# A change to a kernel

A Trainium2 kernel in raw Bass. Each change is traced through the code before it is run; then its result is given, and at the end why.

## The inputs

From the reference program:

~~~python
kernel_name = 'mk_gnn_preln_d2_gnn_r32_376f50'
~~~

The reference program's inputs, by name, type and shape:

~~~text
x: float32 [50000, 128]
src: int32 [25000]
dst: int32 [25000]
edge_attr_64: float32 [25000, 64]
L0_gnn_W_embed: float32 [128, 128]
L0_gnn_a_src: float32 [4, 32]
L0_gnn_a_dst: float32 [4, 32]
L0_gnn_W_lin: float32 [128, 128]
L0_gnn_bias: float32 [128]
L1_gnn_W1: float32 [320, 128]
L1_gnn_b1: float32 [128]
L1_gnn_W2: float32 [128, 128]
L1_gnn_b2: float32 [128]
L1_gnn_Wa: float32 [64, 1]
L1_gnn_ba: float32 [1]
~~~

## The kernel

This version passes the check below. Parts that the changes do not touch are left out, as marked.

~~~python
from contextlib import ExitStack
import concourse.bass as bass
from concourse import mybir
F32 = mybir.dt.float32
BF16 = mybir.dt.bfloat16
I32 = mybir.dt.int32
U8 = mybir.dt.uint8
ALU = mybir.AluOpType
ACT = mybir.ActivationFunctionType
AX_X = mybir.AxisListType.X
P = 128
D = 128
# ... lines 13 to 15 left out
ROWS = 8
NODES_PER_IT = P * ROWS
# ... lines 18 to 20 left out
def gnn_program(nc, x, src, dst, bond, w_embed, a_src, a_dst, w_lin, bias0, w1, b1, w2, b2, wa, ba, out):
    N = x.shape[0]
    E = src.shape[0]
    BOND = bond.shape[1]
    COLS = -(-E // P)
    COLS += -COLS % COLS_PER_IT
    ITS = COLS // COLS_PER_IT
    FULL = E // COLS
    TAIL = E - FULL * COLS
    LAST = FULL
    assert FULL == P - 1 and 0 < TAIL < COLS and ITS % 2 == 1
    assert ITS == -(-N // NODES_PER_IT) and (NODES_PER_IT * ITS - N) % ROWS == 0
    PAD = N + P - 1
    def node0(it):
        return N - NODES_PER_IT if isinstance(it, int) and it == ITS - 1 else NODES_PER_IT * it
    def past(k):
        return not isinstance(k, int) or k > 0
    ROWS_OUT = N + 4 * P
    W = 2 * D
    halves = out.rearrange("n (s d) -> (n s) d", s=2)
    bonds2 = nc.dram_tensor("bond_rows", (2 * P * COLS, BOND), F32, kind="Internal").ap()
    bonds = bonds2[0:P * COLS, :]
# ... lines 43 to 49 stand in the diff
            return ctx.enter_context(nc.sbuf_tensor(name, shape, dt))
        def sem(name):
            return ctx.enter_context(nc.semaphore(name))
        ps = [ctx.enter_context(nc.psum_tensor(f"bank{i}", [P, 512], F32)) for i in range(8)]
        G4 = COLS_PER_IT
        HW = D + HEADS
        H = sb("H", [P, COLS * HW])
        H3 = H[:, :].rearrange("p (j w) -> p j w", w=HW)
        Z = H3[:, :, D:HW]
        BD = sb("BD", [P, COLS * BOND])
        XE = sb("XE", [P, 2, COLS_PER_IT, 2, D])
        XN = sb("XN", [P, 2, ROWS, D])
        R = sb("R", [P, 16, D])
        TS = sb("TS", [P, 2, 512])
        O = sb("O", [P, 2, ROWS, D])
        BS = sb("BS", [P, 2, COLS_PER_IT, D])
        key0i = BD[:, 0:COLS].bitcast(I32)
        key1i = BD[:, COLS:2 * COLS].bitcast(I32)
# ... lines 68 to 74 left out
        Rw = R[:, :, :].rearrange("p t d -> p (t d)")
# ... lines 76 to 91 left out
        ones = BD[:, 12032:12032 + P]
# ... lines 93 to 97 left out
        w2s = BD[:, 12288:12288 + D]
        abr = BD[:, 11776:11776 + 2 * D].rearrange("p (k d) -> p k d", k=2)
        zeros = BD[:, 11520:11520 + 2 * D]
        wabr = BD[:, 12416:12416 + BOND]
        babr = sb("babr", [P, 1])
        b1c = sb("b1c", [P, 1])
        brow, rest = (BD[0:3, 8704 + n * 2 * D:8704 + (n + 1) * 2 * D].rearrange("p (n d) -> p n d", n=2) for n in range(2))
        high, mid = (BD[0:3, 9216 + n * D:9216 + (n + 1) * D].bitcast(BF16).rearrange("p (n d) -> p n d", n=2) for n in range(2))
        b3 = sb("b3", [3, 2, 512], BF16)
        on3 = sb("on3", [3, P], BF16)
        LN = 24
        st = sb("st", [P, 4, LN // 2, 6])
        std = sb("std", [P, 4, LN])
        rstd = sb("rstd", [P, 4, LN])
        nmr = sb("nmr", [P, 4, LN])
# ... lines 113 to 115 left out
        count = BD[:, 512:512 + (2 * NCH + 1) * COLS].rearrange("p (n j) -> p n j", j=COLS)
        hit = BD[:, 2304:2304 + CH * COLS]
        lane = BD[:, 10240:10240 + COLS]
        left = BD[:, 10496:10496 + COLS]
        rank = BD[:, 10752:10752 + COLS].bitcast(I32)
        pairs = BD[:, 11008:11008 + 2 * COLS].bitcast(I32).rearrange("p (j s) -> p j s", s=2)
        falls = BD[:, 9760:9760 + COLS]
        rank1 = sb("rank1", [P, 1], I32)
        pair1 = sb("pair1", [P, 2], I32)
        unsorted = sb("unsorted", [P, 1], I32)
        down = sb("down", [P, 1])
        Nf = XN[:, :, :, :].rearrange("p u r d -> p (u r d)")
        Xf = XE[:, :, :, :, :].rearrange("p u c s d -> p (u c s d)")
        Of = O[:, :, :, :].rearrange("p u r d -> p (u r d)")
        Bf = BS[:, :, :, :].rearrange("p u c d -> p (u c d)")
        hend, emask, rsrc, bond1 = *(Bf[:, n * COLS:(n + 1) * COLS] for n in range(3)), Bf[:, 920:920 + BOND]
        sidx = Bf[:, 3 * COLS:4 * COLS].bitcast(I32)
        breaks = Bf[:, 4 * COLS:5 * COLS + 1]
        pen, penn = breaks[:, 0:COLS], breaks[:, 1:COLS + 1]
        def col(j):
# ... lines 136 to 142 stand in the diff
        def edge(it, g):
            return G4 * (it - AHEAD) + g
        def edge_gathers(pool, it, landed, first=False):
            for c in range(G4):
# ... lines 147 to 158 stand in the diff
            eng.dma_start(idx0[:, s, :], bass.AP(tensor=keys.tensor, offset=0, ap=[[COLS, P], [1, G4]])).then_inc(ld_first, 16)
        ix_known, ix_again, ld_again = sem("ix_known"), sem("ix_again"), sem("ld_again")
        pads_set, tri_init, consts, zeroed, wchain = (sem(n) for n in (
            "pads_set", "tri_init", "consts", "zeroed", "wchain"))
        (checked, summed, order_known, ld_all, ranks_ready, rank_copied, rank_go, ranked_out, ld_ranked, lanes_set, counted) = (
            sem(n) for n in ("checked", "summed", "order_known", "ld_all", "ranks_ready", "rank_copied", "rank_go", "ranked_out",
                             "ld_ranked", "lanes_set", "counted"))
        dummy_rows, b_parts = sem("dummy_rows"), sem("b_parts")
        bond_tail, bond_rows, bond_zero, ld_unranked = (sem(n) for n in ("bond_tail", "bond_rows", "bond_zero", "ld_unranked"))
        def setup_sync(sp):
            load_first(sp, 0, src)
            sp.wait_ge(pads_set, 3)
            for t, a in ((key0i, dst), (key1i, src)):
                sp.dma_start(t[0:SPLIT, :], a[0:SPLIT * COLS].rearrange("(p j) -> p j", j=COLS)).then_inc(ld_idx, 16)
                sp.dma_start(t[SPLIT:FULL, :], a[SPLIT * COLS:FULL * COLS].rearrange("(p j) -> p j", j=COLS)).then_inc(ld_idx, 16)
# ... lines 174 to 182 left out
            with sp.If(flag > 0):
                sp.dma_start(H[:, 0:E].bitcast(I32), dst.rearrange("(o e) -> o e", o=1).to_broadcast([P, E])).then_inc(ld_all, 16)
# ... lines 185 to 193 left out
        def setup_scalar(act):
# ... lines 195 to 201 left out
            act.dma_start(brow[:, 0, :], bias0.rearrange("(o c) -> o c", o=1).to_broadcast([3, D])).then_inc(ld_bias, 16)
            act.dma_start(brow[:, 1, :], b2.rearrange("(o c) -> o c", o=1).to_broadcast([3, D])).then_inc(ld_bias, 16)
            act.dma_start(wes[:, 0:D], w_embed).then_inc(ld_w, 16)
            act.dma_start(wls[:, 0:D], w_lin).then_inc(ld_w, 16)
            act.dma_start(abr[:, 0, :], a_src.rearrange("(o h) d -> o (h d)", o=1).to_broadcast([P, D])).then_inc(ld_w, 16)
            act.dma_start(abr[:, 1, :], a_dst.rearrange("(o h) d -> o (h d)", o=1).to_broadcast([P, D])).then_inc(ld_w, 16)
# ... lines 208 to 211 left out
            act.dma_start(wabr[:, :], wa.rearrange("c o -> o c").to_broadcast([P, BOND])).then_inc(ld_w, 16)
            act.dma_start(babr[:, :], ba.rearrange("(o c) -> o c", o=1).to_broadcast([P, 1])).then_inc(ld_w, 16)
            with nc.allow_non_contiguous_dma(reason="a bias per partition"):
                act.dma_start(b1c[:, :], b1.rearrange("(p o) -> p o", o=1)).then_inc(ld_w, 16)
        def setup_gpsimd(pool):
# ... lines 217 to 231 left out
            with pool.If(pool.value_load(unsorted[0:1, 0:1]) > 0):
# ... lines 233 to 236 left out
                with pool.Fori(0, COLS) as j:
                    nc.gpsimd.tensor_copy(rank1[:, :], rank[:, bass.ds(j, 1)]).then_inc(rank_copied, 1)
                    nc.gpsimd.tensor_copy(pair1[:, :], pairs[:, bass.ds(j, 1), :].rearrange("p o s -> p (o s)")).then_inc(rank_copied, 1)
                    nc.gpsimd.tensor_copy(bond1[:, :], H[:, bass.ds(j * BOND, BOND)]).then_inc(rank_copied, 1)
                    pool.wait_ge(rank_copied, 3 * j + 3)
                    pool.sem_inc(rank_go, 1)
                    pool.indirect_dma_start(ranked, bass.IndirectOffsetOnAxis(rank1[:, 0:1], 0), pair1[:, :], None,
                                            bounds_check=lim, oob_is_err=True).then_inc(ranked_out, 16)
                    pool.indirect_dma_start(bonds, bass.IndirectOffsetOnAxis(rank1[:, 0:1], 0), bond1[:, :], None,
# ... lines 246 to 256 left out
        def setup_vector(dve):
# ... lines 258 to 269 left out
            nc.vector.memset(st[:, :, :, :], 0.0)
# ... lines 271 to 284 left out
            link(nc.vector.tensor_tensor(rest, brow, high, ALU.subtract))
            link(nc.vector.tensor_copy(mid, rest))
            nc.vector.tensor_scalar(brow, high, ident[0:3, 0:1], None, ALU.mult)
            link(nc.vector.tensor_tensor(rest, rest, mid, ALU.subtract))
            link(nc.vector.scalar_tensor_tensor(brow, mid, ident[0:3, 1:2], brow, ALU.mult, ALU.add))
            for layer in range(2):
                c = 3 + layer
                nc.vector.scalar_tensor_tensor(b3[:, layer, 0:c * D].rearrange("p (c d) -> p c d", d=D),
                                               rest[:, layer, :].unsqueeze(1).to_broadcast([3, c, D]), ident[0:3, 2:3],
                                               brow[:, layer, :].unsqueeze(1).to_broadcast([3, c, D]), ALU.mult, ALU.add
# ... lines 295 to 298 left out
            with dve.If(dve.value_load(unsorted[0:1, 0:1]) > 0):
# ... lines 300 to 311 left out
                with dve.Fori(0, COLS) as j:
                    k = key0[:, bass.ds(j, 1)]
# ... lines 314 to 319 left out
                    for c in range(NCH):
                        keys = H[:, c * CH * COLS:(c + 1) * CH * COLS]
                        before = ltri[:, P + c * CH:P + (c + 1) * CH].rearrange("p (q o) -> p q o", o=1).to_broadcast([P, CH, COLS])
                        chain_j(nc.vector.scalar_tensor_tensor(hit, keys, k, ltri[:, 0:1].to_broadcast([P, CH * COLS]),
                                                               ALU.is_lt, ALU.mult, accum_out=count[:, c, bass.ds(j, 1)]))
                        chain_j(nc.vector.scalar_tensor_tensor(hit3, keys.rearrange("p (q j) -> p q j", j=COLS), k, before,
                                                               ALU.is_equal, ALU.mult, accum_out=count[:, NCH + c, bass.ds(j, 1)]))
                    chain_j(nc.vector.tensor_scalar(left, lane, lane[:, bass.ds(j, 1)], None, ALU.is_lt))
                    chain_j(nc.vector.scalar_tensor_tensor(hit[:, 0:COLS], key0[:, :], k, left, ALU.is_equal, ALU.mult,
                                                           accum_out=count[:, 2 * NCH, bass.ds(j, 1)]))
# ... lines 330 to 346 left out
        stc = st[:, 0, :, :]
        st3 = st[:, :, :, :].rearrange("p u t (s m) -> p u (t s) m", s=2)
        sa, var = (Nf[:, n * 16:(n + 1) * 16].rearrange("p (u t) -> p u t", u=2) for n in range(2))
        sm, sc = Nf[:, 32:40], Nf[:, 40:48]
        def mean_of(slot):
            return st3[:, slot, :, 1]
        def spread_of(slot):
            return st3[:, slot, :, 2]
        def stats(tile_ap, t):
            return nc.vector.bn_stats(stc[:, t, :], tile_ap)
        def moments(link, par, lo, hi, done):
            link(nc.vector.tensor_tensor(sm[:, lo:hi], stc[:, lo:hi, 1], stc[:, lo:hi, 4], ALU.subtract))
            nc.vector.tensor_tensor(sa[:, par, lo:hi], stc[:, lo:hi, 1], stc[:, lo:hi, 4], ALU.add)
            nc.vector.tensor_tensor(sc[:, lo:hi], stc[:, lo:hi, 2], stc[:, lo:hi, 5], ALU.add)
            link(nc.vector.tensor_tensor(sm[:, lo:hi], sm[:, lo:hi], sm[:, lo:hi], ALU.mult))
            nc.vector.scalar_tensor_tensor(var[:, par, lo:hi], sm[:, lo:hi], D / 4.0, sc[:, lo:hi], ALU.mult, ALU.add).then_inc(done, 1)
        def scales(link, par, lo, hi, done):
            link(nc.vector.reciprocal(rstd[:, par, lo:hi], std[:, par, lo:hi]))
            nc.vector.scalar_tensor_tensor(nmr[:, par, lo:hi], sa[:, par, lo:hi], -0.5, rstd[:, par, lo:hi],
                                           ALU.mult, ALU.mult).then_inc(done, 1)
        def root(par, lo, hi, done):
            nc.scalar.activation(std[:, par, lo:hi], var[:, par, lo:hi], ACT.Sqrt, bias=epsc[:, 0:1], scale=1.0 / D).then_inc(done, 1)
        def upto(it, last):
# ... lines 370 to 382 stand in the diff
            "l0_var", "l0_std", "l0_norm", "l0_edge_rows", "l0_node_rows"))
        t_ready, ts_ready, mm_done, h_taken, out_taken = (sem(n) for n in (
            "l0_transposed", "l0_ts", "l0_products", "l0_h_taken", "l0_out_taken"))
        h1_ready, rows_done = sem("l0_h1"), sem("l0_rows")
        prepared, vchain = sem("l0_prepared"), sem("l0_vchain")
        psT, psA, psB = ps[0:2], ps[2:4], ps[4:8]
        def every4(eng, body):
            for it in range(ITS):
                body(it, it % 4, it // 4)
        def nodes(it):
            return 0 <= it < ITS
        def edges(it):
            return AHEAD <= it < STOP
        def ahead(it):
            return it < ITS
        def rows_turn(it):
            return ITS + (1, 2, 4)[it - ITS]
        def late_turn(it):
            return ITS + (3, 5, 6)[it - ITS]
        def edge_turns(it):
            return it // 4 + (it % 4 >= AHEAD)
        def rows_stored(eng, *slots):
            for u in slots:
                for half in range(2):
# ... lines 407 to 413 stand in the diff
        def rows_sync(sp, flag):
# ... lines 415 to 424 stand in the diff
                if nodes(it - 3):
                    store(it - 3, 1)
                if nodes(it - 2):
                    store(it - 2, 0)
# ... lines 429 to 436 stand in the diff
                    n = E // PIECES
                    sp.dma_start(bonds2[bass.ds(flag * (P * COLS) + it * n, n), :].rearrange("e c -> (e c)").rearrange("(a m) -> a m", a=P),
                                 bond[it * n:(it + 1) * n, :].rearrange("e c -> (e c)").rearrange("(a m) -> a m", a=P)
# ... lines 440 to 448 stand in the diff
            def link(ins):
                links[0] += 1
                ins.then_inc(prepared, 1)
                dve.wait_ge(prepared, links[0])
            def measure(it, lo, hi):
                u, last = it % 4, None
                for pair in range(lo, hi):
                    g = pair // 2
                    if not (edges(it) if pair % 2 else nodes(it)):
                        continue
                    if pair == 0:
                        dve.wait_ge(ld_xn[u], 16 * (it // 4 + 1))
# ... lines 461 to 478 stand in the diff
                nc.vector.reciprocal(rstd[:, u, lo:hi], std[:, u, lo:hi]).then_inc(vchain, 1)
                dve.wait_ge(vchain, turn)
                nc.vector.scalar_tensor_tensor(nmr[:, u, lo:hi], mean_of(u)[:, lo:hi], -1.0, rstd[:, u, lo:hi],
                                               ALU.mult, ALU.mult).then_inc(norm_ready, 1)
            def source_scales(it):
                nc.vector.tensor_copy(rsrc[:, edge(it, 0):edge(it, G4)], rstd[:, it % 4, SRC:16:4])
            def take(it, g):
                u = it % 4
                if nodes(it) and nodes(it - 4) and g % 2 == 0:
                    dve.wait_ge(st_o[u][g // 2], 16 * (it // 4))
                if edges(it - 4) and g == 0:
                    dve.wait_ge(st_b[u], 16 * edge_turns(it - 4))
                dve.wait_ge(mm_done, G4 * it + g + 1)
                lo, hi = 0 if nodes(it) else 2, 3 if edges(it) else 2
# ... lines 493 to 505 stand in the diff
                nc.vector.tensor_scalar(hmask[:, :], key0[:, :], key0[:, 0:1], None, ALU.is_equal)
                link(nc.vector.tensor_tensor(same[:, 1:COLS], key0[:, 1:COLS], key0[:, 0:COLS - 1], ALU.is_equal))
                nc.vector.tensor_scalar(e[:, 0:COLS - 1], nsame[:, 0:COLS - 1], -1.0, 1.0, ALU.mult, ALU.add)
                link(nc.vector.tensor_scalar(e[:, COLS - 1:COLS], key0[:, COLS - 1:COLS], nextf[:, 0:1], None, ALU.not_equal))
                link(nc.vector.tensor_tensor(hends, e, hmask[:, :], ALU.mult))
            def scatter_rows():
                nc.vector.tensor_reduce(hashead[:, :], hends, AX_X, ALU.add)
                link(nc.vector.tensor_tensor(emask[:, :], e, hends, ALU.subtract))
                nc.vector.tensor_scalar(nextf[:, :], hashead[:, :], -far, far, ALU.mult, ALU.add)
                link(nc.vector.tensor_scalar(off, emask[:, :], -far, far, ALU.mult, ALU.add))
                nc.vector.tensor_tensor(sidx[:, :], off, key0[:, :], ALU.add)
                link(nc.vector.tensor_tensor(hidx[:, :], nextf[:, :], key0[:, 0:1], ALU.add))
                nc.vector.tensor_scalar(key1[:, :], key1[:, :], 2.0, 1.0, ALU.mult, ALU.add)
            def logit_weights():
                dve.wait_ge(ld_w, 16 * 11)
                for k, res in ((0, wes[:, D:D + HEADS]), (1, wls[:, D:D + HEADS])):
                    prod = BD[:, 10752 + k * D:10752 + (k + 1) * D]
# ... lines 523 to 529 left out
            rs4 = rsrc.unsqueeze(2).to_broadcast([P, COLS, HEADS])
# ... lines 531 to 563 left out
            def body(it):
                if it:
                    take(it - 1, G4 - 1)
                if edges(it):
# ... lines 568 to 572 left out
                if edges(it + 1) and not ahead(it + 1):
                    measure(it + 1, 4, 8).then_inc(var_ready, 1)
                if ahead(it + 1):
                    scales((it + 1) % 4, 0, LN if nodes(it - 2) else 16, it + 2)
                    if edges(it + 1):
# ... lines 578 to 591 left out
                if edges(it + 1):
# ... lines 593 to 604 left out
                if edges(it + 1):
# ... lines 606 to 623 left out
                if edges(it + 1):
# ... lines 625 to 629 left out
                if edges(it + 2) and not ahead(it + 2):
# ... lines 631 to 652 left out
            for n in range(2):
                hs = slice(2 * n, 2 * n + 2)
                nc.vector.tensor_tensor(Z[:, :, hs], Z[:, :, hs], run[:, :, hs], ALU.subtract).then_inc(s_shift, 1)
# ... lines 656 to 660 left out
            link(last)
            for h in range(HEADS):
                last = nc.vector.tensor_tensor_scan(run[:, ::-1, h], nsame[:, ::-1], run[:, ::-1, h], 0.0, ALU.mult, ALU.max)
            link(last)
        def rows_scalar(act):
            def take_h(it, g):
                act.wait_ge(mm_done, G4 * it + g + 1)
                nc.scalar.copy(H3[:, edge(it, g):edge(it, g) + 1, :], psA[g % 2][:, 0:HW].unsqueeze(1)).then_inc(h_taken, 1)
            def root(u, lo, hi, turn):
                act.wait_ge(var_ready, turn)
                nc.scalar.activation(std[:, u, lo:hi], spread_of(u)[:, lo:hi], ACT.Sqrt, bias=epsc[:, 0:1],
                                     scale=1.0 / D).then_inc(std_ready, 1)
            def scale_nodes(it, g):
                u = it % 4
                if g % 2 == 0 and nodes(it - 4):
# ... lines 676 to 690 stand in the diff
            def body(it):
                for g in range(G4):
                    act.wait_ge(t_ready, G4 * it + g + 1)
                    if G4 * it + g >= 2:
                        act.wait_ge(mm_done, G4 * it + g - 1)
                    lo, hi = 0 if nodes(it) else 2 * D, 4 * D if edges(it) else 2 * D
                    nc.scalar.activation(TS[:, g % 2, lo:hi], psT[g % 2][:, lo:hi], ACT.Relu).then_inc(ts_ready, 1)
                    if g == 0 and edges(it - 1):
                        take_h(it - 1, G4 - 1)
                    if g and edges(it):
                        take_h(it, g - 1)
                    if g < 2 and nodes(it):
                        scale_nodes(it, g + 2)
                    if g >= 2 and nodes(it + 1):
                        scale_nodes(it + 1, g - 2)
# ... lines 706 to 713 left out
                    if g == 1 and edges(it + 1) and not ahead(it + 1):
# ... lines 715 to 724 left out
                    act.wait_ge(dummy_rows, 16 * 4)
                    act.wait_ge(bond_tail, 16)
                body(it)
            take_h(STOP - 1, G4 - 1)
            nc.scalar.activation(std[:, 0, 0:1], epsc[:, :], ACT.Exp)
            for n in range(2):
                hs = slice(2 * n, 2 * n + 2)
                act.wait_ge(s_shift, n + 1)
                nc.scalar.activation(Z[:, :, hs], Z[:, :, hs], ACT.Exp).then_inc(s_exp, 1)
        def rows_tensor(pe):
            def flip(it, g):
                u = it % 4
                if edges(it):
                    pe.wait_ge(re_ready, edge(it, g) + 1)
                if nodes(it):
# ... lines 740 to 746 stand in the diff
            def product(it, g):
                a, b, t = psA[g % 2], psB[g], TS[:, g % 2, :]
                if it:
                    pe.wait_ge(out_taken, G4 * it + g - 3)
                if edges(it) and edge(it, g) >= 2:
                    pe.wait_ge(h_taken, edge(it, g) - 1)
                lo, hi = 0 if nodes(it) else 2 * D, 3 * D + HEADS if edges(it) else 2 * D
                nc.tensor.matmul(b[:, lo:hi], on3[:, :], b3[:, 0, lo:hi], start=True, stop=False, skip_group_check=True)
                pe.wait_ge(ts_ready, G4 * it + g + 1)
                if edges(it):
                    nc.tensor.matmul(a[:, 0:D + HEADS], t[:, SRC * D:(SRC + 1) * D], wes[:, :], start=True, stop=True, skip_group_check=True)
                if nodes(it):
                    for r in range(2):
                        last = nc.tensor.matmul(b[:, r * D:(r + 1) * D], t[:, r * D:(r + 1) * D], wls[:, 0:D],
                                                start=False, stop=r == 1 and not edges(it), skip_group_check=True)
                if edges(it):
                    last = nc.tensor.matmul(b[:, 2 * D:3 * D + HEADS], t[:, DST * D:(DST + 1) * D], wls[:, :],
# ... lines 764 to 775 left out
        RO4 = [BD[:, a:a + 1024].rearrange("p (c w) -> p c w", w=W) for a in (3072, 0, 1024, 2048)]
        HR, TAILROW = BD[:, 8192:8448], BD[:, 8448:8576]
        DG = [BD[:, 8704 + u * 512:9216 + u * 512].rearrange("p (c q) -> p c q", q=P) for u in range(4)]
        TW, JOIN = BD[:, 10752:10752 + HW], BD[:, 10884:10884 + D]
        rec = BD[:, 11012:11076].rearrange("p (n c h) -> p n c h", n=4, h=HEADS)
        small = BD[:, 11076:11108].rearrange("p (n h) -> p n h", h=HEADS)
        tot, drop = small[:, 0:2, :], small[:, 2:4, :]
        w_head, w_tail, denom = small[:, 4, :], TW[:, D:HW], small[:, 5, :]
        m_h, m_t = (Nf[:, 512 + n * 256:768 + n * 256] for n in range(2))
        p_h, p_t = (Nf[:, 1024 + n * 256:1280 + n * 256] for n in range(2))
        carry_mask, tail_mask = Nf[:, 1536:1664], Nf[:, 1664:1792]
        work = Xf.rearrange("p (s h q) -> p s h q", s=2, q=256)
        sc_done = [sem(f"sc_done{u}") for u in range(4)]
        st_h = [sem(f"sc_kept{u}") for u in range(4)]
        (sc_x1, sc_var, sc_std, sc_norm, sc_h1, sc_rows, sc_chain, sc_carry, sc_heads, sc_tail, sc_tailrow) = (
            sem("sc_" + n) for n in ("x1", "var", "std", "norm", "h1", "rows", "chain", "carry", "heads",
                                     "tail", "tail_row"))
        sc_diag, sc_dgo, sc_picked, sc_keys, sc_ends, sc_drop, sc_weights, sc_masks, sc_tailw = (sem("sc_" + n) for n in (
            "diagonals", "diag_go", "picked", "keys", "ends", "drop", "weights", "masks", "tail_weighed"))
# ... lines 795 to 801 stand in the diff
        def load_bonds(sp, it, u):
            sp.dma_start(BC4[u], bonds.rearrange("(p j) c -> p (j c)", j=COLS)[:, bass.ds(blk(it) * (G4 * BOND), G4 * BOND)]
                         ).then_inc(ld_c[u], 16)
        def sums_sync(sp):
            def body(it, u, k):
                sp.wait_ge(sc_h1, it + 1)
                sp.wait_ge(sc_picked, it + 1)
                sp.sem_inc(sc_lgo, 1)
                if upto(it, ITS - 2):
                    sp.wait_ge(sc_x1, it + 2)
                else:
                    sp.wait_ge(sc_tailw, 1)
                sp.dma_start(H3[:, bass.ds(it * G4, G4), 0:D], RO4[u][:, :, 0:D]).then_inc(st_h[u], 16)
                if upto(it, ITS - 5):
                    load_base(sp, it + 4, u)
# ... lines 817 to 826 left out
        def sums_vector(dve):
# ... lines 828 to 832 left out
            def body(it, u, k):
# ... lines 834 to 839 left out
                at = bass.ds(it * G4, G4)
                hv = H3[:, at, 0:D]
                pv = Z[:, at, :].unsqueeze(3).to_broadcast([P, G4, HEADS, HD])
                h3 = hv.rearrange("p c (h d) -> p c h d", d=HD)
                after = bass.ds(it * G4 + G4, G4)
                def step(c):
                    j = it * G4 + c
                    left_of = col(j if isinstance(it, int) and j == 0 else j - 1)
                    mark(nc.vector.scalar_tensor_tensor(H[:, col(j)], H[:, left_of], same[:, bass.ds(j, 1)], H[:, col(j)],
# ... lines 849 to 851 left out
                if before:
                    dve.wait_ge(sc_std, it)
                    mark(nc.vector.reciprocal(rstd[:, prev, 0:G4], std[:, prev, 0:G4]))
                else:
                    mark(nc.vector.memset(rstd[:, prev, 0:G4], 0.0))
                need(2)
                step(0)
                if before:
                    mark(nc.vector.tensor_tensor(rstd[:, prev, 0:G4], rstd[:, prev, 0:G4], emask[:, bass.ds(it * G4 - G4, G4)],
                                                 ALU.mult))
                else:
                    mark(nc.vector.memset(nmr[:, prev, 0:G4], 0.0))
# ... lines 864 to 869 left out
                if before:
                    nc.vector.scalar_tensor_tensor(nmr[:, prev, 0:G4], mean_of(prev)[:, 0:G4], -1.0, rstd[:, prev, 0:G4],
                                                   ALU.mult, ALU.mult).then_inc(sc_norm, 1)
                if more:
                    mark(nc.vector.tensor_tensor(rec[:, 2 + par, :, :], rec[:, par, :, :],
                                                 rsrc[:, after].unsqueeze(2).to_broadcast([P, G4, HEADS]), ALU.mult))
# ... lines 876 to 888 left out
                dve.wait_ge(ld_b[u], 16 * (k + 1))
# ... lines 890 to 892 left out
                nc.vector.tensor_tensor(RO4[u][:, :, D:W], hv, BS4[u], ALU.add).then_inc(sc_x1, 1)
                if before:
                    dve.wait_ge(sc_h1, it)
                    last4 = RO4[(u + 3) % 4]
                    nc.vector.tensor_tensor(last4[:, :, D:W], last4[:, :, D:W], last4[:, :, 0:D], ALU.add).then_inc(sc_rows, 1)
                dve.wait_ge(sc_x1, it + 1)
                for pair in range(2):
                    last = nc.vector.bn_stats(st[:, par, pair, :], RO4[u][:, 2 * pair:2 * pair + 2, D:W].rearrange("p c d -> p d c"))
# ... lines 901 to 912 left out
            def join_weights(at):
# ... lines 914 to 928 left out
                for s, m in enumerate((p_h, p_t)):
                    for half in range(2):
                        last = nc.vector.tensor_tensor(work[:, s, :, half * P:(half + 1) * P],
                                                       ps[1 + half][:, :].rearrange("p (h q) -> p h q", q=P),
                                                       m[:, half * P:(half + 1) * P].unsqueeze(1).to_broadcast([P, HEADS, P]), ALU.add)
# ... lines 934 to 937 left out
                nc.vector.tensor_tensor(drop[:, 0, :], edge_max[:, 0, :], tot[:, 0, :], ALU.subtract)
                nc.vector.tensor_tensor(drop[:, 1, :], edge_max[:, 1, :], tot[:, 1, :], ALU.subtract).then_inc(sc_drop, 1)
# ... lines 940 to 948 left out
            mark(nc.vector.tensor_tensor(rec[:, 3, :, :], rec[:, 1, :, :], rsrc[:, 0:G4].unsqueeze(2).to_broadcast([P, G4, HEADS]),
# ... lines 950 to 959 left out
            def per_head(v):
                return v.unsqueeze(2).to_broadcast([P, HEADS, HD])
# ... lines 962 to 964 left out
            link(nc.vector.reciprocal(rstd[:, 0, 0:G4], std[:, 0, 0:G4]))
            link(nc.vector.tensor_tensor(rstd[:, 0, 0:G4], rstd[:, 0, 0:G4], emask[:, COLS - G4:COLS], ALU.mult))
            nc.vector.scalar_tensor_tensor(nmr[:, 0, 0:G4], mean_of(0)[:, 0:G4], -1.0, rstd[:, 0, 0:G4],
# ... lines 968 to 977 left out
            link(nc.vector.tensor_tensor(HR[:, D:W], ps[6][:, 0:D], JOIN, ALU.add))
            link(stats(HR[:, D:W], 0))
            moments(link, 1, 0, 1, sc_var)
            dve.wait_ge(sc_h1, ITS)
            nc.vector.tensor_tensor(RO4[0][:, :, D:W], RO4[0][:, :, D:W], RO4[0][:, :, 0:D], ALU.add).then_inc(sc_rows, 1)
            dve.wait_ge(sc_std, ITS + 1)
            link(nc.vector.reciprocal(rstd[:, 1, 0:1], std[:, 1, 0:1]))
            link(nc.vector.tensor_tensor(rstd[:, 1, 0:1], rstd[:, 1, 0:1], hashead[:, :], ALU.mult))
            nc.vector.scalar_tensor_tensor(nmr[:, 1, 0:1], sa[:, 1, 0:1], -0.5, rstd[:, 1, 0:1],
                                           ALU.mult, ALU.mult).then_inc(sc_norm, 1)
            dve.wait_ge(sc_h1, ITS + 1)
            nc.vector.tensor_tensor(HR[:, D:W], HR[:, D:W], HR[:, 0:D], ALU.add).then_inc(sc_rows, 1)
            dve.wait_ge(sc_tail, 1)
            nc.vector.tensor_copy(TAILROW, ps[7][:, 0:D]).then_inc(sc_tailrow, 1)
        def sums_tensor(pe):
# ... lines 993 to 995 left out
            for q in range(2):
                last = nc.tensor.transpose(ps[0][:, q * P:(q + 1) * P], key0[:, q * (COLS - 1):q * (COLS - 1) + 1].to_broadcast([P, P]),
                                           ident[:, :])
            last.then_inc(sc_keys, 1)
            for q in range(2):
                for h in range(HEADS):
                    last = nc.tensor.transpose(ps[1 + q][:, h * P:(h + 1) * P], edge_max[:, q, h:h + 1].to_broadcast([P, P]),
                                               ident[:, :])
            last.then_inc(sc_ends, 1)
            def body(it, u, k):
                pe.wait_ge(sc_diag, it + 1)
                pe.wait_ge(sc_x1, it + 1)
                for c in range(G4):
                    first = isinstance(it, int) and it == 0 and c == 0
                    final = isinstance(it, int) and it == ITS - 1 and c == G4 - 1
                    nc.tensor.matmul(ps[6][:, 0:D], DG[u][:, c, :], BS4[u][:, c, :], start=first, stop=final, skip_group_check=True)
# ... lines 1012 to 1019 left out
        def sums_scalar(act):
            def root(par, lo, hi, spread):
                nc.scalar.activation(std[:, par, lo:hi], spread, ACT.Sqrt, bias=epsc[:, 0:1], scale=1.0 / D).then_inc(sc_std, 1)
            def diagonals(it, u):
                act.sem_inc(sc_dgo, 1)
                for c in range(G4):
                    last = nc.scalar.activation(DG[u][:, c, :], ident[:, :], ACT.Copy, scale=hend[:, bass.ds(it * G4 + c, 1)])
                last.then_inc(sc_diag, 1)
            def body(it, u, k):
# ... lines 1029 to 1036 left out
                for c in range(G4):
                    last = nc.scalar.activation(RO4[u][:, c, 0:D], RO4[u][:, c, D:W], ACT.Relu, bias=nmr[:, par, c:c + 1],
                                                scale=rstd[:, par, c:c + 1])
# ... lines 1040 to 1051 left out
            nc.scalar.activation(HR[:, 0:D], HR[:, D:W], ACT.Relu, bias=nmr[:, 1, 0:1], scale=rstd[:, 1, 0:1]).then_inc(sc_h1, 1)
        def sums_gpsimd(pool):
            lim = pool.to_reg(ROWS_OUT - 1)
            rows_stored(pool, 0, 1, 2, 3)
            def body(it, u, k):
                pool.wait_ge(sc_rows, it + 1)
                for c in range(G4):
                    pool.indirect_dma_start(out, bass.IndirectOffsetOnAxis(sidx[:, it * G4 + c:it * G4 + c + 1], 0), RO4[u][:, c, :], None,
# ... lines 1060 to 1062 left out
            pool.indirect_dma_start(out, bass.IndirectOffsetOnAxis(hidx[:, 0:1], 0), HR, None,
# ... lines 1064 to 1067 left out
        XD2 = [BD[:, 7168 + u * 512:7680 + u * 512] for u in range(2)]
        XS4 = [XE[:, u, 2 * v:2 * v + 2, :, :].rearrange("p c s d -> p (c s) d") for u in range(2) for v in range(2)]
        HS, BT, HID, MS = (Nf[:, n * 512:(n + 1) * 512] for n in range(4))
        S2 = [O[:, u, :, :].rearrange("p r d -> p (r d)") for u in range(2)]
        UPD = [BS[:, u, :, :].rearrange("p c d -> p (c d)") for u in range(2)] + [TS[:, u, :] for u in range(2)]
        junk = Rw[:, 0:768]
        cnt, tt, kcol, kdif = (Rw[:, 768 + 4 * n:772 + 4 * n] for n in range(4))
        bprod = Rw[:, 1024:1024 + G4 * BOND]
        HDST = Rw[:, 1280:1280 + G4 * D]
# ... lines 1077 to 1079 left out
        S4 = [BD[:, 2048 + n * 2048:4096 + n * 2048] for n in range(2)]
        junk4, upto4 = BD[:, 256:256 + 10 * P], BD[:, 1536:1536 + G4 * P]
# ... lines 1082 to 1092 left out
        srow = BD[0:1, 9216:9216 + len(ROWED) * P].bitcast(I32)
        ocol = BD[:, 12160:12160 + len(ROWED)].bitcast(I32)
        flat = halves.bitcast(U8).rearrange("n c -> (n c)").rearrange("(o c) -> o c", o=1)
        XR2 = [BD[:, n * D:(n + 1) * D] for n in range(2)]
# ... lines 1097 to 1103 left out
        def messages_sync(sp):
            regs = []
            def fetch_rows(it):
                for k, n in enumerate(ROWED):
# ... lines 1108 to 1112 left out
                    for r in range(P * turn // SPAN, P * (turn + 1) // SPAN):
                        if r % LOADED == 0:
                            regs[:] = [sp.alloc_register(f"row{k}_{r + n}") for n in range(LOADED)]
                            sp.load(regs, srow[:, k * P + r:k * P + r + LOADED])
                        at = sp.snap(regs[r % LOADED], donate=True, min_val=0, max_val=2 * (N - 1) * ROWB)
                        sp.dma_start(XR2[k % 2][r:r + 1, :].bitcast(U8), flat[:, bass.ds(at, ROWB)]).then_inc(ld_r[k % 2], 16)
# ... lines 1119 to 1132 left out
        def messages_gpsimd(pool):
            def fetch(it, c):
                u, j = it % 4, blk(it) * G4 + c
                pool.indirect_dma_start(XS4[u][:, c, :], None, halves, bass.IndirectOffsetOnAxis(gidx[:, j, 0:1], 0),
                                        bounds_check=None, oob_is_err=False).then_inc(ld_s[u], 16)
            def body(it, u, k):
# ... lines 1139 to 1142 left out
                for part in parts:
# ... lines 1144 to 1146 left out
                    for c in part:
                        pool.indirect_dma_start(halves, bass.IndirectOffsetOnAxis(sx[:, (u + 1) % 4, c:c + 1], 0),
# ... lines 1149 to 1161 left out
        def messages_vector(dve):
            FILLS = 5
            STEPS = FILLS + 3
            def fill(it, u, base):
# ... lines 1166 to 1176 left out
                for c in reversed(range(G4)):
# ... lines 1178 to 1182 left out
                    else:
                        v = mark(nc.vector.scalar_tensor_tensor(H[:, col(j)], H[:, col(j + 1)], nsame[:, bass.ds(j, 1)], H[:, col(j)],
                                                                ALU.mult, ALU.add))
                    if c < G4 - 1:
                        last = nc.vector.scalar_tensor_tensor(xd[:, (c + 1) * D:(c + 2) * D], HR[:, 0:D], hmask[:, bass.ds(j + 1, 1)],
                                                              H[:, col(j + 1)], ALU.mult, ALU.add)
                dve.wait_ge(ms_chain, v)
                nc.vector.scalar_tensor_tensor(xd[:, 0:D], HR[:, 0:D], hmask[:, bass.ds(q * G4, 1)],
                                               H[:, col(q * G4)], ALU.mult, ALU.add).then_inc(ms_fill, 1)
                return v
            def weigh(it, u, k, base):
                dve.wait_ge(ld_c[u], 16 * (k + 1))
                nc.vector.tensor_tensor(bprod.rearrange("p (c b) -> p c b", b=BOND), BC4[u].rearrange("p (c b) -> p c b", b=BOND),
                                        wabr[:, :].unsqueeze(1).to_broadcast([P, G4, BOND]), ALU.mult).then_inc(ms_chain, 1)
# ... lines 1197 to 1203 left out
            def wide_keys(it, u):
                for c in range(G4):
                    kc = key1[:, bass.ds(blk(it) * G4 + c, 1)]
# ... lines 1207 to 1210 left out
            def pair_keys(it, u):
                for c in range(G4):
                    kc = key1[:, bass.ds(blk(it) * G4 + c, 1)]
# ... lines 1214 to 1219 left out
            def match(it, u, early, reused, base):
# ... lines 1221 to 1233 left out
                k4 = key1[:, bass.ds(q * G4, G4)]
                link(nc.vector.tensor_tensor(kdif, spare[:, :], k4, ALU.subtract))
# ... lines 1236 to 1267 left out
        def messages_scalar(act):
            def columns(it):
                nc.scalar.copy(kcol, key1[:, bass.ds(blk(it) * G4, G4)]).then_inc(ms_col, 1)
# ... lines 1271 to 1288 left out
            def take_hidden(it):
# ... lines 1290 to 1292 left out
                nc.scalar.activation(HID, bH[:, :], ACT.Relu, bias=b1c[:, 0:1]).then_inc(ms_hidr, 1)
# ... lines 1294 to 1332 left out
        def messages_tensor(pe):
            def keys(it, u, k):
# ... lines 1335 to 1340 left out
                for c in range(G4):
                    last = nc.tensor.transpose(bK[u % 2][:, c * D:(c + 1) * D], kcol[:, c:c + 1].to_broadcast([P, P]), ident[:, :])
                last.then_inc(ms_keys, 1)
                for c in range(G4):
                    last = nc.tensor.transpose(bB[0:BOND, c * D:(c + 1) * D], BC4[u % 4][:, c * BOND:(c + 1) * BOND], ident[:, :])
# ... lines 1346 to 1353 left out
            def flip(it, u, k):
# ... lines 1355 to 1357 left out
                for c in range(G4):
                    rows = XS4[u % 4][:, c, :]
                    if by_rows(it, c):
                        n = ROWED.index(it)
                        pe.wait_ge(ld_r[n % 2], 16 * P * (n // 2 + 1))
                        rows = XR2[n % 2]
                    last = nc.tensor.transpose(bS[:, c * D:(c + 1) * D], rows, ident[:, :])
# ... lines 1365 to 1462 left out
def kernel(**inputs):
# ... lines 1464 to 1469 left out
    for name in _INS:
        a = _np.ascontiguousarray(inputs[name])
        arrays[f"in_{name}_dram"] = a
        args.append(nc.dram_tensor(f"in_{name}_dram", a.shape, _mybir.dt.from_np(a.dtype), kind="ExternalInput").ap())
    n = inputs["x"].shape[0]
    args.append(nc.dram_tensor("out_0_dram", (n + 512, 256), _mybir.dt.float32, kind="ExternalOutput").ap())
# ... lines 1476 to 1478 left out
~~~

## The check

Each version is built for the chip and then run in the instruction-level simulator with its race detector on. The run must end, and the outputs must be finite and agree with the reference within bounds. A version can fail by a data race, a semaphore race, a deadlock, NaN or inf, wrong values, a read of memory that it has not written, or a refusal by the build. The simulator fills memory that was never written with NaN and refuses most reads of bytes that still belong to an earlier tile.

## Change 1, to the kernel above

~~~diff
--- before.py
+++ after.py
@@ -43,7 +43,7 @@
     PIECES = 50
     assert E % PIECES == 0 and E // PIECES * BOND % P == 0
     ranked = nc.dram_tensor("ranked_edges", (P * COLS, 2), I32, kind="Internal").ap()
-    spill = nc.dram_tensor("base_rows", (P, COLS * D), F32, kind="Internal").ap()
+    spill = nc.dram_tensor("base_rows", (P, COLS * W), F32, kind="Internal").ap()
     ctx = ExitStack()
     with ctx:
         def sb(name, shape, dt=F32):
@@ -136,7 +136,7 @@
             return bass.ds(j * HW, D)
         AHEAD = 3
         STOP = ITS + AHEAD
-        XA = [t.rearrange("p (g q d) -> p g q d", g=G4, q=4) for t in (Nf, Of, Rw, Xf)]
+        XA = [t.rearrange("p (h q g d) -> p h q g d", h=2, q=4, g=2) for t in (Nf, Of, Rw, Xf)]
         ld_xn = [sem(f"l0_nodes{u}") for u in range(4)]
         ld_xe = [[sem(f"l0_gathered{u}{c}") for c in range(G4)] for u in range(4)]
         N0, N1, DST, SRC = range(4)
@@ -147,12 +147,12 @@
                 if it >= AHEAD + 4:
                     pool.wait_ge(out_taken, G4 * (it - 4) + c + 1)
                 for s in range(2):
-                    pool.indirect_dma_start(XA[it % 4][:, c, SRC - s, :], None, x,
+                    pool.indirect_dma_start(XA[it % 4][:, c // 2, SRC - s, c % 2, :], None, x,
                                             bass.IndirectOffsetOnAxis(idx0[:, s, c:c + 1] if first else gidx[:, edge(it, c), s:s + 1], 0),
                                             bounds_check=None, oob_is_err=False).then_inc(landed[c], 16)
         def load_nodes(sp, it):
-            sp.dma_start(XA[it % 4][:, :, 0:2, :].rearrange("p g q d -> p g (q d)"),
-                         x[node0(it):node0(it) + NODES_PER_IT, :].rearrange("(p g r) c -> p g (r c)", g=G4, r=2)
+            sp.dma_start(XA[it % 4][:, :, 0:2, :, :].rearrange("p h q g d -> p h (q g d)"),
+                         x[node0(it):node0(it) + NODES_PER_IT, :].rearrange("(p h k) c -> p h (k c)", h=2, k=4)
                          ).then_inc(ld_xn[it % 4], 16)
         ld_idx, ld_w, ld_bias, ld_first = sem("ld_idx"), sem("ld_w"), sem("ld_bias"), sem("ld_first")
         def load_first(eng, s, keys):
@@ -370,13 +370,14 @@
             return not isinstance(it, int) or it <= last
         run = ZD[:, :, :]
         s_shift, s_exp = sem("sm_shifted"), sem("sm_exp")
-        BS4 = [BD[:, 4096 + u * 512:4608 + u * 512].rearrange("p (c d) -> p c d", d=D) for u in range(4)]
+        BW4 = [BD[:, 4096 + u * 1024:5120 + u * 1024].rearrange("p (c w) -> p c w", w=W) for u in range(4)]
+        BS4 = [t[:, :, D:W] for t in BW4]
         ld_b = [sem(f"sc_base{u}") for u in range(4)]
         def cols_of(it):
-            return bass.ds(it * G4 * D, G4 * D)
+            return bass.ds(it * G4 * W, G4 * W)
         def load_base(sp, it, u):
-            sp.dma_start(BS4[u].rearrange("p c d -> p (c d)"), spill[:, cols_of(it)]).then_inc(ld_b[u], 16)
-        OT = [BD[:, u * 3072:(u + 1) * 3072].rearrange("p (g w) -> p g w", g=G4) for u in range(4)]
+            sp.dma_start(BW4[u].rearrange("p c w -> p (c w)"), spill[:, cols_of(it)]).then_inc(ld_b[u], 16)
+        OT = [BD[:, u * 3072:(u + 1) * 3072].rearrange("p (h r g s d) -> p h r g s d", h=2, r=3, g=2, s=2) for u in range(4)]
         st_o = [[sem(f"l0_stored{u}{half}") for half in range(2)] for u in range(4)]
         st_b = [sem(f"l0_spilled{u}") for u in range(4)]
         var_ready, std_ready, norm_ready, re_ready, rn_ready = (sem(n) for n in (
@@ -407,7 +408,7 @@
                     eng.wait_ge(st_o[u][half], 16 * (ITS // 4 + 2 * (u == (ITS - 1) % 4)))
                 eng.wait_ge(st_b[u], 16 * (ITS // 4 + (u == (STOP - 1) % 4)))
         def base_rows(u, g):
-            return OT[u][:, g, 0:4 * D].rearrange("p (r s d) -> p r s d", r=2, s=2)[:, :, 1, :]
+            return OT[u][:, g // 2, 0:2, g % 2, 1, :]
         def rows_gpsimd(pool):
             for it in range(AHEAD + 1, STOP):
                 edge_gathers(pool, it, ld_xe[it % 4])
@@ -415,10 +416,10 @@
             def store(it, half):
                 u = it % 4
                 sp.wait_ge(rows_done, 2 * it + half + 1)
-                rows = out[node0(it):node0(it) + NODES_PER_IT, :].rearrange("(p g r) w -> p g (r w)", g=G4, r=2)
+                rows = out[node0(it):node0(it) + NODES_PER_IT, :].rearrange("(p h k) w -> p h (k w)", h=2, k=4)
                 p0 = (NODES_PER_IT * ITS - N) // ROWS if it == ITS - 1 else 0
                 for lo, hi in ((p0, 32), (32, P)) if p0 else ((0, P),):
-                    sp.dma_start(rows[lo:hi, 2 * half:2 * half + 2, :], OT[u][lo:hi, 2 * half:2 * half + 2, 0:4 * D]
+                    sp.dma_start(rows[lo:hi, half, :], OT[u][lo:hi, half, 0:2, :, :, :].rearrange("p r g s d -> p (r g s d)")
                                  ).then_inc(st_o[u][half], 16)
             for it in range(STOP):
                 u = it % 4
@@ -429,8 +430,8 @@
                 if edges(it) or nodes(it + 4):
                     sp.wait_ge(out_taken, G4 * (it + 1))
                 if edges(it):
-                    sp.dma_start(spill[:, edge(it, 0) * D:edge(it, G4) * D].rearrange("p (c d) -> p c d", c=G4),
-                                 OT[u][:, :, 5 * D:6 * D]).then_inc(st_b[u], 16)
+                    sp.dma_start(spill[:, edge(it, 0) * W:edge(it, G4) * W].rearrange("p (h m) -> p h m", h=2),
+                                 OT[u][:, :, 2, :, :, :].rearrange("p h g s d -> p h (g s d)")).then_inc(st_b[u], 16)
                 if nodes(it + 4):
                     load_nodes(sp, it + 4)
                 if it < PIECES:
@@ -440,9 +441,10 @@
                                  ).then_inc(bond_rows, 16)
             for u in range(4):
                 sp.wait_ge(st_b[u], 16 * (ITS // 4 + (u == (STOP - 1) % 4)))
-            for half in range(2):
-                sp.wait_ge(st_o[1][half], 16 * (ITS // 4))
             for n in range(4):
+                if n % 2 == 0:
+                    for half in range(2):
+                        sp.wait_ge(st_o[1 + n // 2][half], 16 * (ITS // 4))
                 load_base(sp, n, n)
         def rows_vector(dve):
             links = [0]
@@ -461,18 +463,19 @@
                     if pair % 2:
                         dve.wait_ge(ld_xe[u][g], 32 * edge_turns(it))
                     q = 2 * (pair % 2)
-                    last = nc.vector.bn_stats(st[:, u, pair, :], XA[u][:, g, q:q + 2, :].rearrange("p q d -> p d q"))
+                    last = nc.vector.bn_stats(st[:, u, pair, :], XA[u][:, g // 2, q:q + 2, g % 2, :].rearrange("p q d -> p d q"))
                 return last
             def measure_rows(it, g):
                 dve.wait_ge(out_taken, G4 * it + g + 1)
                 return nc.vector.bn_stats(st[:, (it + 3) % 4, 8 + g, :], base_rows(it % 4, g).rearrange("p r d -> p d r"))
             def center_src(it):
                 u = it % 4
-                nc.vector.tensor_tensor(XA[u][:, :, SRC, :], XA[u][:, :, SRC, :],
-                                        mean_of(u)[:, SRC:16:4].unsqueeze(2).to_broadcast([P, G4, D]), ALU.subtract)
+                rows = XA[u][:, :, SRC, :, :]
+                nc.vector.tensor_tensor(rows, rows, mean_of(u)[:, SRC:16:4].rearrange("p (h g) -> p h g", h=2).unsqueeze(3)
+                                        .to_broadcast([P, 2, 2, D]), ALU.subtract)
             def scale_dst(it, g):
                 u, t = it % 4, 4 * g + DST
-                nc.vector.tensor_scalar(OT[u][:, g, 4 * D:5 * D], XA[u][:, g, DST, :], rstd[:, u, t:t + 1], nmr[:, u, t:t + 1],
+                nc.vector.tensor_scalar(OT[u][:, g // 2, 2, g % 2, 0, :], XA[u][:, g // 2, DST, g % 2, :], rstd[:, u, t:t + 1], nmr[:, u, t:t + 1],
                                         ALU.mult, ALU.add).then_inc(re_ready, 1)
             def scales(u, lo, hi, turn):
                 dve.wait_ge(std_ready, turn)
@@ -493,13 +496,13 @@
                 b = psB[g]
                 if edges(it):
                     nc.vector.tensor_copy(ZD[:, edge(it, g):edge(it, g) + 1, :], b[:, 3 * D:3 * D + HEADS].unsqueeze(1))
-                nc.vector.tensor_tensor(OT[u][:, g, :].rearrange("p (r s d) -> p r s d", r=3, s=2)[:, lo:hi, 1, :],
-                                        b[:, lo * D:hi * D].rearrange("p (r d) -> p r d", d=D), XA[u][:, g, lo:hi, :],
+                nc.vector.tensor_tensor(OT[u][:, g // 2, lo:hi, g % 2, 1, :],
+                                        b[:, lo * D:hi * D].rearrange("p (r d) -> p r d", d=D), XA[u][:, g // 2, lo:hi, g % 2, :],
                                         ALU.add).then_inc(out_taken, 1)
             def add_rows(it, half):
                 dve.wait_ge(h1_ready, 2 * it + half + 1)
-                rows = OT[it % 4][:, 2 * half:2 * half + 2, 0:4 * D].rearrange("p g (r s d) -> p g r s d", r=2, s=2)
-                nc.vector.tensor_tensor(rows[:, :, :, 1, :], rows[:, :, :, 1, :], rows[:, :, :, 0, :], ALU.add).then_inc(rows_done, 1)
+                rows = OT[it % 4][:, half, 0:2, :, :, :].rearrange("p r g s d -> p (r g) s d")
+                nc.vector.tensor_tensor(rows[:, :, 1, :], rows[:, :, 1, :], rows[:, :, 0, :], ALU.add).then_inc(rows_done, 1)
             far = float(2 ** 20)
             e, off, hends = BD[:, 9760:9760 + COLS], BD[:, 9956:9956 + COLS], BD[:, 10240:10240 + COLS]
             def edge_ends():
@@ -676,15 +679,15 @@
                     act.wait_ge(st_o[u][g // 2], 16 * (it // 4))
                 for r in range(2):
                     t = 4 * g + r
-                    last = nc.scalar.activation(OT[u][:, g, 2 * r * D:(2 * r + 1) * D], XA[u][:, g, r, :], ACT.Identity,
+                    last = nc.scalar.activation(OT[u][:, g // 2, r, g % 2, 0, :], XA[u][:, g // 2, r, g % 2, :], ACT.Identity,
                                                 bias=nmr[:, u, t:t + 1], scale=rstd[:, u, t:t + 1])
                 last.then_inc(rn_ready, 1)
             def normal_rows(it, g):
                 u, slot = it % 4, (it + 3) % 4
                 for r in range(2):
                     t = 16 + 2 * g + r
-                    w = 2 * r * D
-                    last = nc.scalar.activation(OT[u][:, g, w:w + D], OT[u][:, g, w + D:w + 2 * D], ACT.Relu,
+                    row = OT[u][:, g // 2, r, g % 2, :, :]
+                    last = nc.scalar.activation(row[:, 0, :], row[:, 1, :], ACT.Relu,
                                                 bias=nmr[:, slot, t:t + 1], scale=rstd[:, slot, t:t + 1])
                 if g % 2:
                     last.then_inc(h1_ready, 1)
@@ -740,7 +743,7 @@
                     pe.wait_ge(rn_ready, G4 * it + g + 1)
                 if G4 * it + g >= 2:
                     pe.wait_ge(ts_ready, G4 * it + g - 1)
-                rows = (OT[u][:, g, 0:D], OT[u][:, g, 2 * D:3 * D], OT[u][:, g, 4 * D:5 * D], XA[u][:, g, SRC, :])
+                rows = (*(OT[u][:, g // 2, r, g % 2, 0, :] for r in range(3)), XA[u][:, g // 2, SRC, g % 2, :])
                 for q in range(0 if nodes(it) else 2, 4 if edges(it) else 2):
                     last = nc.tensor.transpose(psT[g % 2][:, q * D:(q + 1) * D], rows[q], ident[:, :])
                 last.then_inc(t_ready, 1)
@@ -795,7 +798,7 @@
         sc_lgo = sem("sc_load_go")
         sc_gathers = sem("sc_gather_indices")
         FETCH = 4
-        BC4 = [BD[:, 6144 + u * 256:6400 + u * 256] for u in range(4)]
+        BC4 = [BD[:, 11108 + u * 256:11364 + u * 256] for u in range(4)]
         ld_c = [sem(f"ms_bonds{u}") for u in range(4)]
         def blk(it):
             return it * -1 + (ITS - 1)
~~~

### Trace

1. Hunks in order.
 - `spill` widens to `COLS * W`.
 - `XA` becomes [p,h,q,g,d], and the gathers and `load_nodes` are re-indexed.
 - `BW4` takes BD 4096:8192, `BS4` is its upper D half, and `load_base` moves W columns.
 - `OT` becomes [p,h,r,g,s,d], with `base_rows` and the row stores following.
 - The spill DMA now reads `OT[u][:, :, 2, :, :, :]`, both s halves.
 - The end waits become st_o[1] before bases 0 and 1, and st_o[2] before bases 2 and 3.
 - `measure`, `center_src`, `scale_dst`, `take`, `add_rows`, `scale_nodes`, `normal_rows` and `flip` are re-indexed.
 - `BC4` moves from 6144 to 11108.

2. Sizes. `e` spans 9760:9956 before `off` begins, which gives COLS = 196 and ITS = 49 with G4 = 4. `BC4` slots of 256 give BOND = 64, so BD holds 12544 columns. STOP = 52. Four OT slots of 3072 end at 12288, as before. Only DRAM grows.

3. Do nodes keep their rows? `load_nodes` puts source row 8p+4h+k at q*2+g = k. For h=1, k=3 that is q=1, g=1. The store writes (r g s d) to row 4h+2r+g, also k=3 for r=1, g=1. Each side is 512 columns per h on load and 1024 on store. The mapping closes: every row returns to its own place.

4. Are the statistics indices still right? `measure` with pair=5 has g=2, q=2 and reads `XA[u][:, 1, 2:4, 0, :]`, which is DST and SRC of edge group 2. `bn_stats` slot 5 splits into t=10, 11 = 4g+DST, 4g+SRC. `center_src` takes t = 3, 7, 11, 15 as (h g), matching g = 2h+g'. `take` reads r from lo to hi with both operands [P, r, D]. `add_rows` merges r (stride 512) and g (stride 256), which is a legal merge. No mismatch.

5. Spill columns. The DMA writes (h g s d) into edge(it,0)*256 onward, so edge c sits at c*256 with its base in the upper 128. `cols_of` reads it*1024 onward, and `BS4` selects D:W. The first half is the normalised dst row, written by `scale_dst` for the same iteration and never used as a base. No unwritten read arises. Its RAW order also holds: re_ready lets PE flip, then product gives mm_done, then DVE gives out_taken, on which sync waits.

6. Region of BW4. Slots 0 and 1 are 4096:6144, inside OT[1] (3072:6144). Slots 2 and 3 are 6144:8192, inside OT[2] (6144:9216). Row stores of u=1 are it = 1, 5, ..., 45, twelve of them, and 16*(49//4) = 192. u=2 has it = 2, ..., 46, also 192. The split store at it=48 belongs to u=0. All st_b are waited first. That part closes on the moved wait.

7. BC4 at 11108:12132 follows `small`, which ends at 11108, and stays below ocol at 12160. It lies in OT[3]; the lines that issue the first `load_bonds` are left out. XD2 at 7168:8192 shares with BW4[3]; its first fill and its waits are also left out. Nothing printed shows a clash.

8. New reader of s=0. Before, the spill read only 5D:6D of each group. Now it also reads the 4D:5D place, r=2, s=0. Who overwrites that next? `scale_dst(it+4, g)` on VectorE, into the same OT[u]. Which wait makes it later than the end of spill(it)?

9. The printed wait is in `take`: `if edges(it - 4) and g == 0: dve.wait_ge(st_b[u], ...)`, followed by `dve.wait_ge(mm_done, G4 * it + g + 1)`. Take it=49, u=1, previous spill it=45. `flip(49, 0)` needs `re_ready >= edge(49,0)+1`, which `scale_dst(49,0)` supplies. mm_done 197 needs that flip. VectorE runs its stream in order, so `scale_dst(49,0)` must stand before the whole call `take(49,0)`, or it would hang. Hence it also stands before the st_b[1] wait. That wait protects s=1, written by `take`, but comes too late for s=0.

10. Does another path order it? `scale_dst` itself has no wait. `scales` waits std_ready and vchain, which rest on ld_xe and statistics. The gathers for it=49 wait out_taken for it=45, the same event that merely allows the spill to start. `center_src` and `measure` do not touch st_b. For it+4 < 49 the node load issued on the same queue after the spill gives ld_xn; the Trainium skill says the semaphore write follows earlier writes of the same SDMA engine, which may cover mid trips on silicon. For it=49, 50, 51, `nodes(it)` is false, so there is no ld_xn at all, and spills 45, 46 and 47 have no such cover.

11. Could the left-out lines of the row body hold a st_b wait? The call order there is not printed, but the old code needed st_b only for s=1, and `take` supplies it. No hunk adds one near `scale_dst`. First trips: edges begin at it=3, so `scale_dst(7,·)` is the first writer against spill(3), which is issued after out_taken 16. The time distance is about three iterations, so values would normally survive; the s=0 half is not consumed anyway. Only the ordering is missing.

12. Other WAR places. Node stores already read both s halves, and `scale_nodes` waits st_o. In the sums phase sync waits sc_h1 and sc_picked before refilling BW4[u], whose readers are the add and the PE product. These look covered.

13. Weighing. Layout, counts and space agree. The one open access is the widened spill read of OT[u] r=2, s=0 against `scale_dst` four iterations later, ordered by nothing printed. The forecast is that the race detector reports this SBUF read against the VectorE write. Values would stay correct. The remaining doubt is an unseen wait in the vector body.

Verdict before the run: it fails with a data race (chance of passing: 23 in 100).

### Result

The version failed with a data race.

~~~text
RaceCondition: Single-core race (core 0)
WRITE(BD) without proper synchronization with prior op READ(BD) that updates l0_spilled3 to 192, but this WRITE only waited on l0_spilled3 >= 176. The prior op is SDMA packets on HWDGE queue of SP (qSPDynamicHW) engines 0,1,2,3,4,5,6,7,8,9,10,11,12,13,14,15 (#243 on engine 0).
Prior Instruction I-739 :  SP DMACopy wait:S[l0_out_taken]>=192 out=[dt.float32@base_rows_set+45056:[[50176, 128], [512, 2], [1, 512]]] in=[dt.float32@BD_set+10240:[[12544, 128], [1536, 2], [1, 512]]] queue=qSPDynamicHW mode=Copy oob_is_err=True cce_op=AluOpType.bypass single_packet=False ant_dge_precooked=True  update:S[l0_spilled3]+=16
Current Instruction I-18554 : DVE TensorScalarPtr wait:S[l0_norm]>=55 out=[dt.float32@BD_set+10240:[[12544, 128], [1, 128]]] in=[dt.float32@XE_set+512:[[2048, 128], [1, 128]], dt.float32@rstd_set+74:[[96, 128], [1, 1]], dt.float32@nmr_set+74:[[96, 128], [1, 1]]] op0=AluOpType.mult reverse0=False op1=AluOpType.add reverse1=False apply_transpose=False is_tensor_scalar_addr=False is_scalar_tensor_tensor=False is_tensor_tensor_scan=False negate_second_output=False  update:S[l0_edge_rows]++1
~~~

## Trying a fix

Steps 8 to 10 found this fault. Offset 45056 = 176*256 is `spill` for it=47, reading `OT[3]`; the write at BD 10240 is `scale_dst(51, 0)`. It needs l0_spilled3 >= 192 but holds 176, from `take(47, 0)`. The wait belongs in `scale_dst`.

~~~diff
--- before.py
+++ after.py
@@ -476,4 +476,6 @@
             def scale_dst(it, g):
                 u, t = it % 4, 4 * g + DST
+                if edges(it - 4):
+                    dve.wait_ge(st_b[u], 16 * edge_turns(it - 4))
                 nc.vector.tensor_scalar(OT[u][:, g // 2, 2, g % 2, 0, :], XA[u][:, g // 2, DST, g % 2, :], rstd[:, u, t:t + 1], nmr[:, u, t:t + 1],
                                         ALU.mult, ALU.add).then_inc(re_ready, 1)
~~~

For it=51, `edge_turns(47)` is 11 + 1, so VectorE waits for 192 before writing. The next increment, from it=51, follows `take(51, 3)` and cannot race the wait. The spill of it-4 depends on older products and row sums, so a deadlock is unlikely. What remains is a clash hidden so far: `BC4` inside `OT[3]`, whose first load is left out. Chance of passing: 80 in 100.

The patched version passed the check.

The run confirms that a wait on `st_b[u]` inside `scale_dst` removes the race and brings no deadlock; the patched version was not run on a chip. The order is real, and the widened spill is kept. The wait is repeated for each g, and the one in `take` is now redundant; neither adds order beyond the need. The `BC4` move was not tested alone.

## Why change 1 failed

The deciding rule is that an overwrite must be ordered after the DMA's read. The Trainium skill's DMA page gives the completion semaphore as that order. Before the change the spill read only `5 * D:6 * D`, which `take` overwrites behind its own wait.

On a chip the overlap could tear only the lower half of a spilled row. In the printed code `BS4` takes `D:W` and nothing reads the lower half, so outputs would likely stay right (not run).

The trace in hindsight. Steps 8 and 9 decided it and hold. Step 10's "spills 45, 46 and 47 have no such cover" holds for ld_xn but overlooks `st_o`: `take(48, 0)` waits for store(44,0), issued on the same queue after spill 45, and `take(48, 2)` waits for store(44,1), issued there after spill 46 and before spill 47. Within one ring a later packet's write comes after an earlier packet's read, which likely explains why the report names 51 and not 49. By the same ring rule, step 11's "Only the ordering is missing" is false for the first trips, and step 13's "ordered by nothing printed" is too wide: up to it=48, `load_nodes(it)` follows the spill of it-4 on the same queue, and `measure` waits for its `ld_xn` before the statistics that `scale_dst` uses. Step 11 rested on left-out body lines; the message settles that no sufficient wait stood there. Step 7 left the timing of `load_bonds` and XD2 open; the patched version keeps that layout and passes, in the simulator only.

To carry over. When a DMA's source is widened, find the next writer of each newly read part and check that the completion wait, or another wait that comes after the read, stands before that writer, not merely before the writer of the old part. Look hardest at the last trips, where loads that gave order by accident have ended.
